# Layer norms re-pipelined over four groups, with work shared between Vector, Scalar and GpSimd and the final store folded in

A Trainium2 kernel in raw Bass, reviewed for correctness before it was run.

## The reference

~~~python
import numpy as np
import jax
import jax.numpy as jnp
def _softmax(x, axis=-1):
    return jax.nn.softmax(x, axis=axis)
def _gelu(x):
    return jax.nn.gelu(x, approximate=True)
def _silu(x):
    return jax.nn.silu(x)
def _sigmoid(x):
    return jax.nn.sigmoid(x)
def _layernorm(x, axis=-1, eps=1e-05):
    m = jnp.mean(x, axis=axis, keepdims=True)
    v = jnp.var(x, axis=axis, keepdims=True)
    return (x - m) / jnp.sqrt(v + eps)
def _scatter_add(tgt, idx, src, axis=0):
    return tgt.at[idx].add(src)
def _segment_sum(src, seg, n):
    return jax.ops.segment_sum(src, seg, n)
kernel_name = 'mk_adj_resnorm_d4_adj_r2_a52e85'
def setup_inputs(seed: int=0):
    np.random.seed(seed)
    _w = jnp.asarray
    def _rec_inputs():
        import jax
        import jax.numpy as jnp
        _gk = jax.random.key(seed)
        x = -0.000929 + 1 * jax.random.normal(jax.random.fold_in(_gk, 1), (8, 1024, 64), jnp.float32)
        _a = jax.random.bernoulli(jax.random.fold_in(_gk, 2), 0.00390625, (1024, 1024))
        _a = jnp.logical_or(_a, jnp.swapaxes(_a, -1, -2))
        _a = jnp.logical_or(_a, jnp.eye(1024, dtype=bool))
        _af = _a.astype(jnp.float32)
        adj = _af
        return (x, adj)
    x, adj = _rec_inputs()
    def _L0_gnn_setup():
        import jax, jax.numpy as jnp
        import numpy as np
        NEG_INF = -1e+16
        def gat_layer(x, graph, W, b):
            h = x @ W
            s = jnp.einsum('bnd,bmd->bnm', h, h) * graph
            s = jnp.where(s == 0.0, NEG_INF, s)
            a = jax.nn.softmax(s, axis=2)
            return jnp.einsum('bnm,bmd->bnd', a, h) + b
        key = jax.random.key(seed)
        k1, k2, k3, k4, k5, k6 = jax.random.split(key, 6)
        B, N, C_IN, HID, HEADS, C_OUT = (16, 512, 64, 128, 8, 64)
        flow_x = jax.random.normal(k1, (B, N, C_IN), dtype=jnp.float32)
        graph = jax.random.randint(k2, (N, N), 0, 2).astype(jnp.float32)
        Wh = jax.random.normal(k3, (HEADS, C_IN, HID), dtype=jnp.float32)
        bh = jax.random.normal(k4, (HEADS, HID), dtype=jnp.float32)
        W_out = jax.random.normal(k5, (HID * HEADS, C_OUT), dtype=jnp.float32)
        b_out = jax.random.normal(k6, (C_OUT,), dtype=jnp.float32)
        return {'flow_x': flow_x, 'graph': graph, 'Wh': Wh, 'bh': bh, 'W_out': W_out, 'b_out': b_out}
    _L0_gnn_all = _L0_gnn_setup()
    _L0_gnn_in = {k: v for k, v in _L0_gnn_all.items() if k in ('Wh', 'bh', 'W_out', 'b_out')}
    del _L0_gnn_all
    def _L1_gnn_setup():
        import jax, jax.numpy as jnp
        import numpy as np
        key = jax.random.key(seed)
        ks = jax.random.split(key, 5)
        B, N, IN, OUT, K, D = (32, 1024, 64, 64, 3, 16)
        x = jax.random.normal(ks[0], (B, N, IN), dtype=jnp.float32)
        A = jax.random.uniform(ks[1], (N, N), dtype=jnp.float32)
        A = A / jnp.sum(A, axis=-1, keepdims=True)
        embedding = jax.random.normal(ks[2], (N, D), dtype=jnp.float32) * 0.3
        weight = jax.random.normal(ks[3], (D, K, IN, OUT), dtype=jnp.float32) * 0.1
        bias = jax.random.normal(ks[4], (D, OUT), dtype=jnp.float32) * 0.1
        return {'x': x, 'A': A, 'embedding': embedding, 'weight': weight, 'bias': bias}
    _L1_gnn_all = _L1_gnn_setup()
    _L1_gnn_in = {k: v for k, v in _L1_gnn_all.items() if k in ('embedding', 'weight', 'bias')}
    del _L1_gnn_all
    def _L2_gnn_setup():
        import jax, jax.numpy as jnp
        import numpy as np
        MAX_STEPS = 3
        key = jax.random.key(seed)
        ks = jax.random.split(key, 7)
        B, N, D = (1, 4096, 64)
        return {'causal_vars': jax.random.normal(ks[0], (B, N, D), dtype=jnp.float32), 'adj_matrix': jax.random.uniform(ks[1], (N, N), dtype=jnp.float32), 'intervention_value': jax.random.normal(ks[2], (B, D), dtype=jnp.float32), 'W1': jax.random.normal(ks[3], (D, 2 * D), dtype=jnp.float32) * (1.0 / np.sqrt(2 * D)), 'b1': jax.random.normal(ks[4], (D,), dtype=jnp.float32) * 0.01, 'W2': jax.random.normal(ks[5], (D, D), dtype=jnp.float32) * (1.0 / np.sqrt(D)), 'b2': jax.random.normal(ks[6], (D,), dtype=jnp.float32) * 0.01, 'intervention_idx': 0}
    _L2_gnn_all = _L2_gnn_setup()
    _L2_gnn_in = {k: v for k, v in _L2_gnn_all.items() if k in ('intervention_value', 'W1', 'b1', 'W2', 'b2')}
    del _L2_gnn_all
    def _L3_gnn_setup():
        import jax, jax.numpy as jnp
        import numpy as np
        ALPHA = 0.2
        THRESHOLD = 0.5
        NEG_INF = -9000000000000000.0
        key = jax.random.key(seed)
        k_in, k_adj, k_W, k_a = jax.random.split(key, 4)
        B, N, C = (32, 512, 64)
        inp = jax.random.normal(k_in, (B, N, C), dtype=jnp.float32)
        adj = jax.random.uniform(k_adj, (N, N), dtype=jnp.float32)
        gain = 1.414
        lim_W = gain * np.sqrt(6.0 / (C + C))
        W = jax.random.uniform(k_W, (C, C), dtype=jnp.float32, minval=-lim_W, maxval=lim_W)
        lim_a = gain * np.sqrt(6.0 / (2 * C + 1))
        a = jax.random.uniform(k_a, (2 * C, 1), dtype=jnp.float32, minval=-lim_a, maxval=lim_a)
        return {'input': inp, 'adj': adj, 'W': W, 'a': a}
    _L3_gnn_all = _L3_gnn_setup()
    _L3_gnn_in = {k: v for k, v in _L3_gnn_all.items() if k in ('W', 'a')}
    del _L3_gnn_all
    return {'x': x, 'adj': adj, 'L0_gnn_Wh': _L0_gnn_in['Wh'], 'L0_gnn_bh': _L0_gnn_in['bh'], 'L0_gnn_W_out': _L0_gnn_in['W_out'], 'L0_gnn_b_out': _L0_gnn_in['b_out'], 'L1_gnn_embedding': _L1_gnn_in['embedding'], 'L1_gnn_weight': _L1_gnn_in['weight'], 'L1_gnn_bias': _L1_gnn_in['bias'], 'L2_gnn_intervention_value': _L2_gnn_in['intervention_value'], 'L2_gnn_W1': _L2_gnn_in['W1'], 'L2_gnn_b1': _L2_gnn_in['b1'], 'L2_gnn_W2': _L2_gnn_in['W2'], 'L2_gnn_b2': _L2_gnn_in['b2'], 'L3_gnn_W': _L3_gnn_in['W'], 'L3_gnn_a': _L3_gnn_in['a']}
def reference(x, adj, L0_gnn_Wh, L0_gnn_bh, L0_gnn_W_out, L0_gnn_b_out, L1_gnn_embedding, L1_gnn_weight, L1_gnn_bias, L2_gnn_intervention_value, L2_gnn_W1, L2_gnn_b1, L2_gnn_W2, L2_gnn_b2, L3_gnn_W, L3_gnn_a):
    import jax
    import jax.numpy as jnp
    def _L0_gnn_ref(flow_x, graph, Wh, bh, W_out, b_out):
        import jax, jax.numpy as jnp
        import numpy as np
        NEG_INF = -1e+16
        def gat_layer(x, graph, W, b):
            h = x @ W
            s = jnp.einsum('bnd,bmd->bnm', h, h) * graph
            s = jnp.where(s == 0.0, NEG_INF, s)
            a = jax.nn.softmax(s, axis=2)
            return jnp.einsum('bnm,bmd->bnd', a, h) + b
        heads = jax.vmap(lambda W, b: gat_layer(flow_x, graph, W, b))(Wh, bh)
        H, B, N, D = heads.shape
        cat = jnp.moveaxis(heads, 0, 2).reshape(B, N, H * D)
        x = jax.nn.leaky_relu(cat, negative_slope=0.01)
        out = gat_layer(x, graph, W_out, b_out)
        return jax.nn.leaky_relu(out, negative_slope=0.01)
    def _L1_gnn_ref(x, A, embedding, weight, bias):
        import jax, jax.numpy as jnp
        import numpy as np
        K = weight.shape[1]
        N = A.shape[-2]
        w = jnp.einsum('nd,dkio->nkio', embedding, weight)
        b = jnp.einsum('nd,do->no', embedding, bias)
        As = [jnp.eye(N, dtype=x.dtype)]
        if K > 1:
            As.append(A)
        for _ in range(2, K):
            As.append(2.0 * (A @ As[-1]) - As[-2])
        A_stack = jnp.stack(As, 0)
        x_g = jnp.einsum('knm,bmc->bnkc', A_stack, x)
        out = jnp.einsum('bnki,nkio->bno', x_g, w)
        return out + b
    def _L2_gnn_ref(causal_vars, adj_matrix, intervention_value, W1, b1, W2, b2, intervention_idx):
        import jax, jax.numpy as jnp
        import numpy as np
        MAX_STEPS = 3
        v = causal_vars.at[:, intervention_idx].set(intervention_value)
        for _ in range(MAX_STEPS):
            effects = jnp.einsum('nm,bmd->bnd', adj_matrix, v)
            h = jnp.concatenate([v, effects], axis=-1)
            h = jax.nn.relu(jnp.einsum('bnk,dk->bnd', h, W1) + b1)
            v = jnp.einsum('bnk,dk->bnd', h, W2) + b2
        return v
    def _L3_gnn_ref(input, adj, W, a):
        import jax, jax.numpy as jnp
        import numpy as np
        ALPHA = 0.2
        THRESHOLD = 0.5
        NEG_INF = -9000000000000000.0
        h = jnp.matmul(input, W)
        C = W.shape[0]
        a_src = a[:C, 0]
        a_dst = a[C:, 0]
        s_src = jnp.matmul(h, a_src)
        s_dst = jnp.matmul(h, a_dst)
        e = jax.nn.leaky_relu(s_src[:, :, None] + s_dst[:, None, :], negative_slope=ALPHA)
        mask = adj > THRESHOLD
        attention = jax.nn.softmax(jnp.where(mask[None, :, :], e, NEG_INF), axis=2)
        h_prime = jnp.matmul(attention, h)
        return jax.nn.elu(h_prime)
    x = _layernorm(x + _L0_gnn_ref(x, adj, L0_gnn_Wh, L0_gnn_bh, L0_gnn_W_out, L0_gnn_b_out), axis=-1)
    x = _layernorm(x + _L1_gnn_ref(x, adj, L1_gnn_embedding, L1_gnn_weight, L1_gnn_bias), axis=-1)
    x = _layernorm(x + _L2_gnn_ref(x, adj, L2_gnn_intervention_value, L2_gnn_W1, L2_gnn_b1, L2_gnn_W2, L2_gnn_b2, 0), axis=-1)
    x = _layernorm(x + _L3_gnn_ref(x, adj, L3_gnn_W, L3_gnn_a), axis=-1)
    return x
_drawn_inputs = setup_inputs
def setup_inputs(seed=0):
    import zlib
    import numpy as np
    out = dict(_drawn_inputs(seed))
    spreads = {}
    factors = {'L0_gnn_b_out': 27.097,
     'L1_gnn_bias': 185.553,
     'L2_gnn_intervention_value': 21.438,
     'L2_gnn_b1': 21.46,
     'L2_gnn_b2': 8.0,
     'L3_gnn_a': 3.881}
    for name, (base, spread) in spreads.items():
        noise = np.random.default_rng([zlib.crc32(name.encode()), seed]).standard_normal(out[name].shape)
        drawn = base * np.exp(spread * noise) if base else spread * noise
        out[name] = jnp.asarray(drawn.astype(out[name].dtype))
    for name, factor in factors.items():
        out[name] = (out[name] * factor).astype(out[name].dtype)
    return out
~~~

## The kernel before

This version passed the check below.

Parts that the change does not touch are left out, as marked.

~~~python
from contextlib import ExitStack
import concourse.bass as bass
from concourse import mybir
F32 = mybir.dt.float32
F32R = mybir.dt.float32r
ALU = mybir.AluOpType
ACT = mybir.ActivationFunctionType
AX = mybir.AxisListType
P = 128
B = 8
N = 1024
C = 64
HEADS = 8
HID = 128
NT = N // P
HALF = N // 2
PAIRS = B // 2
TPH = NT // 2
EMB = 16
ORDERS = 3
STEPS = 3
LEAK_HEADS = 0.01
NEG_HEADS = -1e16
NEG_EDGES = -9000000000000000.0
BIG = 3.0e38
EPS = 1e-5
# ... lines 27 to 40 left out
def constants(nc, ctx, adj):
    def sb(name, shape, dt=F32):
        return ctx.enter_context(nc.sbuf_tensor(name, shape, dt))
# ... lines 44 to 51 left out
    with ExitStack() as local:
        def sem(name):
            return local.enter_context(nc.semaphore(name))
# ... lines 55 to 75 left out
    return k
def stack_parts(block, k, source, stacked, banks, ready, stacked_mm, high_in, low_in):
    slots = len(banks)
    @block.tensor
# ... lines 80 to 91 left out
    def _(dve):
        for n in range(2 * B):
            low = stacked[C:P, n // 2, at(0, n % 2, HALF)]
            dve.wait_ge(high_in, n + 1)
            dve.tensor_tensor(low, banks[n % slots][C:P, :], low.bitcast(F32), ALU.subtract).then_inc(low_in, 1)
def prepare_heads(nc, k, x, Wh, bh, W_out, xs, head_gram, head_w, out_w, head_b, sums):
    with ExitStack() as local:
        def sb(name, shape, dt=F32):
            return local.enter_context(nc.sbuf_tensor(name, shape, dt))
        def sem(name):
            return local.enter_context(nc.semaphore(name))
# ... lines 103 to 105 left out
        banks = [local.enter_context(nc.psum_tensor(f"ph{i}", [P, HALF], F32))[:, :] for i in range(8)]
# ... lines 107 to 109 left out
        W_BANKS = HEADS // 4
# ... lines 111 to 143 left out
        def _(dve):
# ... lines 145 to 154 left out
            for g in range(W_BANKS):
# ... lines 156 to 159 left out
                dve.wait_ge(taken, W_BANKS + 2 * PAIRS + 2 * g + 1)
                dve.tensor_tensor(low, gram, high.bitcast(F32), ALU.subtract).then_inc(taken, 1)
        stack_parts(block, k,
                    lambda b, half: (x_pairs[:, b // 2, at(0, half, HALF)], k[f"dup{b % 2}"][:, :]),
                    xs, banks[4:8], lambda pe: pe.wait_ge(taken, 3 * W_BANKS + 2 * PAIRS),
                    stacked_mm, high_in, low_in)
def prepare_output_head(nc, k, sums, xs, nat):
    with ExitStack() as local:
        def sem(name):
            return local.enter_context(nc.semaphore(name))
        banks = [local.enter_context(nc.psum_tensor(f"po{i}", [P, HALF], F32))[:, :] for i in range(8)]
# ... lines 171 to 188 left out
def prepare_edges(nc, k, x_cur, W, a, nat, src_score, dst_w, x_pairs):
    with ExitStack() as local:
        def sb(name, shape, dt=F32):
            return local.enter_context(nc.sbuf_tensor(name, shape, dt))
        def sem(name):
            return local.enter_context(nc.semaphore(name))
        WIDE = P + 2
# ... lines 196 to 200 left out
        banks = [local.enter_context(nc.psum_tensor(f"pe{i}", [P, HALF], F32))[:, :] for i in range(8)]
# ... lines 202 to 260 left out
QUERY_TURN = 4
HEAD_UNITS, OUTPUT_UNITS, EDGE_UNITS = "heads", "output", "edges"
LAG_EXP, LAG_RECIP, LAG_TURN = 1, 2, 3
# ... lines 264 to 266 left out
def attention(nc, k, kind, values, res, xs=None, head_gram=None, head_w=None, out_w=None, head_b=None,
# ... lines 268 to 272 left out
    with ExitStack() as local:
        def sb(name, shape, dt=F32):
            return local.enter_context(nc.sbuf_tensor(f"{kind}_{name}", shape, dt))
        def psum(name, shape):
            return local.enter_context(nc.psum_tensor(f"{kind}_{name}", shape, F32))
        def sem(name):
            return local.enter_context(nc.semaphore(f"{kind}_{name}"))
        S = psum("S", [P, 2, N])
# ... lines 281 to 338 left out
        def _(pe):
# ... lines 340 to 358 left out
            def scores(U, u, i):
# ... lines 360 to 363 left out
                if i == QUERY_TURN + 1 and not (isinstance(U, int) and U == units - 1):
                    pe.wait_ge(q_low_in, U + 2)
                wait_count(pe, prod_in, U * NT + (i if i == QUERY_TURN else i - 1))
                for n, part in enumerate((q_high, q_low)):
                    for half in range(2):
# ... lines 369 to 371 left out
            def transposes(V, i):
                T = V * NT + i
# ... lines 374 to 380 left out
            def mixing(V, v, half, first, end):
# ... lines 382 to 389 left out
                if end == NT:
                    last.then_inc(mixed_mm, 1)
            def after(V, v, half):
                n = 2 * V + half
                pe.wait_ge(mixed_in, n + 1)
# ... lines 395 to 455 left out
        def _(dve):
            def masking(U, u, i):
                T = U * NT + i
                wait_count(dve, max_in, T - 1)
                if split:
                    dve.wait_ge(scored, T + 1)
                    dve.tensor_tensor(prod[:, i % 2, :], S[:, slot_of(u, i), :], k["graph"][:, i, :],
                                      ALU.mult).then_inc(prod_in, 1)
                else:
                    if i == 0:
# ... lines 466 to 469 left out
                    dve.tensor_scalar(prod[:, i % 2, :], dst[:, u, :], src[:, u, i:i + 1], None,
                                      ALU.add).then_inc(prod_in, 1)
            def flooring(U, i):
                T = U * NT + i
                dve.wait_ge(prod_in, T + 1)
                wait_count(dve, max_in, T - 1)
                if split:
                    dve.tensor_scalar(floor[:, i % 2, :], prod[:, i % 2, :], 0.0, NEG_HEADS,
                                      ALU.is_equal, ALU.mult).then_inc(floor_in, 1)
                else:
                    dve.scalar_tensor_tensor(out=floor[:, i % 2, :], in0=prod[:, i % 2, :], scalar=0.2,
                                             in1=prod[:, i % 2, :], op0=ALU.mult, op1=ALU.max).then_inc(floor_in, 1)
            def maximum(V, v, i):
                T = V * NT + i
                wait_count(dve, floor_in, T + 1)
                wait_apart(dve, exp_in, T - 1, dve_passed)
                if split:
                    in0, in1 = prod[:, i % 2, :], floor[:, i % 2, :]
                else:
                    in0, in1 = floor[:, i % 2, :], k["graph"][:, i, :]
                dve.tensor_tensor_reduce(neg[:, i % 2, :], in0, in1, -1.0, BIG, ALU.add, ALU.min,
                                         neg_max[:, v, i:i + 1]).then_inc(max_in, 1)
            def inverse(V, v, i):
                dve.wait_ge(exp_in, V * NT + i + 1)
                dve.reciprocal(row_inv[:, v, i:i + 1], row_sum[:, v, i:i + 1]).then_inc(inv_in, 1)
            def low_part(W, w):
                if not split:
                    return
                dve.wait_ge(q_high_in, W + 1)
                dve.tensor_tensor(q_low[w][:, :], S[:, query_slot(w), :], q_high[w][:, :].bitcast(F32),
                                  ALU.subtract).then_inc(q_low_in, 1)
            def add_heads(V):
                if kind != HEAD_UNITS:
                    return
                dve.wait_ge(out_mm, V + 1)
                dve.wait_ge(out_in, V + 1)
                dve.tensor_tensor(res[:, batch(V), :], res[:, batch(V), :], back[:, :], ALU.add).then_inc(out_in, 1)
            def unit(U, u, V, V2):
                for s in range(NT):
# ... lines 509 to 520 left out
            if kind == HEAD_UNITS:
                dve.memset(res[:, :, :], 0.0).then_inc(out_in, 1)
            low_part(0, 0)
            def tail(V, V2):
# ... lines 525 to 532 left out
        def _(act):
            def exponent(V, v, i):
                T = V * NT + i
                act.wait_ge(max_in, T + 1)
                wait_count(act, turned, 2 * (T - 3))
                act.activation(e[:, i % 4, :], neg[:, i % 2, :], ACT.Exp, bias=neg_max[:, v, i:i + 1],
                               scale=-1.0, accum_out=row_sum[:, v, i:i + 1]).then_inc(exp_in, 1)
            def take_turned(V, i):
                T, half = V * NT + i, i // TPH
# ... lines 542 to 559 left out
            def take_back(V, v, half):
                n = 2 * V + half
                if kind == HEAD_UNITS:
                    act.wait_ge(head_mm, n + 1)
                    act.activation(above[half][:, :], back[:, :], ACT.Relu, bias=b_now[v][:, 0:1])
                    act.activation(below[half][:, :], back[:, :], ACT.Relu, bias=b_now[v][:, 1:2],
                                   scale=-LEAK_HEADS).then_inc(biased, 1)
                else:
                    act.wait_ge(out_mm, n + 1)
                    out = res[:, half * TPH:(half + 1) * TPH, V, :] if isinstance(V, int) else \
                        res[:, half * TPH:(half + 1) * TPH, bass.ds(V, 1), :].rearrange("p t a c -> p t (a c)")
                    act.activation(out, back[:, 0:TPH * C].rearrange("p (t c) -> p t c", t=TPH), ACT.Copy).then_inc(out_in, 1)
            def behind(V, v, s):
# ... lines 573 to 578 left out
            def unit(U, u, V, V2):
                for s in range(NT):
                    more = not (isinstance(U, int) and U == units - 1)
                    if s == QUERY_TURN - 1 and more:
                        high_part(U + 1, 1 - u)
                    if s == 0 and V2 is not None:
                        take_back(V2, u, 1)
                    if V is not None:
                        behind(V, 1 - u, s)
                    W, same, i = lagged(U, V, s, LAG_TURN)
                    if W is not None:
                        take_turned(W, i)
                    W, same, i = lagged(U, V, s, LAG_EXP)
                    if W is not None:
                        exponent(W, u if same else 1 - u, i)
                    if s == 3 and more:
                        take_destinations(U + 1, 1 - u)
            high_part(0, 0)
            take_destinations(0, 0)
            def tail(V, V2):
                take_back(V2, 0, 1)
                for s in range(NT):
                    behind(V, 1, s)
                    if s == 0:
                        exponent(V, 1, NT - 1)
                    if s < LAG_TURN:
                        take_turned(V, s - LAG_TURN + NT)
                take_back(V, 1, 1)
            run(act, unit, tail)
        @block.gpsimd
        def _(pool):
            def normalise(V, v, i):
                wait_apart(pool, inv_in, V * NT + i + 1, pool_passed)
                pool.tensor_scalar(e[:, i % 4, :], e[:, i % 4, :], row_inv[:, v, i:i + 1], 1.0,
                                   ALU.mult, ALU.mult).then_inc(normed, 1)
            def copy(out, source):
                return pool.tensor_copy(out, source)
            def of_head(tensor, U):
                return tensor[:, U % HEADS]
            def copy_gram(W, w):
                if kind == HEAD_UNITS:
                    wait_apart(pool, q_mm, W - 1, pool_passed)
                    copy(gram[w][:, :, :], of_head(head_gram, W)).then_inc(gram_in, 1)
            def copy_head(W, w):
                if kind == HEAD_UNITS:
                    wait_apart(pool, out_mm, W - 1, pool_passed)
                    copy(w_now[w][:, :], of_head(head_w, W))
                    copy(ow_now[w][:, :], of_head(out_w, W))
                    copy(b_now[w][:, :], of_head(head_b, W)).then_inc(back_in, 1)
            def leaky(V, half):
                if kind == HEAD_UNITS:
                    pool.wait_ge(biased, 2 * V + half + 1)
                    pool.tensor_tensor(cat[half][:, :], above[half][:, :], below[half][:, :],
                                       ALU.subtract).then_inc(cat_in, 1)
            def unit(U, u, V, V2):
                for s in range(NT):
                    if s == 1 and V2 is not None:
                        leaky(V2, 1)
                    if s == AFTER0 + 2 and V is not None:
                        leaky(V, 0)
                    W, same, i = lagged(U, V, s, LAG_RECIP)
                    if W is not None:
                        normalise(W, u if same else 1 - u, i)
                    if s == 0 and not (isinstance(U, int) and U == units - 1):
                        copy_gram(U + 1, 1 - u)
                    if s == 4:
                        copy_head(U, u)
            copy_gram(0, 0)
            def tail(V, V2):
                for s in range(LAG_RECIP):
                    if s == 1:
                        leaky(V2, 1)
                    normalise(V, 1, s - LAG_RECIP + NT)
                leaky(V, 0)
                leaky(V, 1)
            run(pool, unit, tail)
        @block.sync
        def _(sync):
            def load(W, w):
                wait_count(sync, mixed_mm, 2 * (W - 1))
                sync.dma_start(val[w][:, :, :], values(batch(W))).then_inc(val_in[w], 16)
            load(0, 0)
            load(1, 1)
            with sync.Fori(2, units - 1, 2) as W:
                load(W, 0)
                load(W + 1, 1)
def layer_norm(nc, name, x_cur, res, finish, loads=()):
    GROUPS = 2
    ROWS = NT * B // GROUPS
    with ExitStack() as local:
        def sb(n, shape, dt=F32):
            return local.enter_context(nc.sbuf_tensor(f"{name}_{n}", shape, dt))
        def sem(n):
            return local.enter_context(nc.semaphore(f"{name}_{n}"))
        tmp = sb("tmp", [P, GROUPS, ROWS, C])
        mean = sb("mean", [P, GROUPS, ROWS])
        var = sb("var", [P, GROUPS, ROWS])
        std = sb("std", [P, GROUPS, ROWS])
        bias = sb("bias", [P, C])
        step, squared, rooted, centred = sem("step"), sem("squared"), sem("rooted"), sem("centred")
        if finish[0] == "elu":
            act_step, ready_for_exp = sem("act_step"), sem("ready_for_exp")
        if finish[0] == "leaky" or loads:
            loaded = sem("loaded")
        block = local.enter_context(nc.Block())
        rows = "p t b c -> p (t b) c"
        per = NT // GROUPS
        X = [x_cur[:, g * per:(g + 1) * per].rearrange(rows) for g in range(GROUPS)]
        R = [res[:, g * per:(g + 1) * per].rearrange(rows) for g in range(GROUPS)]
        def wide(a):
            return a.unsqueeze(2).broadcast_to([P, ROWS, C])
        @block.sync
        def _(sync):
            for out, source in [l for l in loads] + ([(bias[:, :], finish[1])] if finish[0] == "leaky" else []):
                sync.dma_start(out, source).then_inc(loaded, 16)
        n_loads = len(loads) + (finish[0] == "leaky")
        @block.vector
        def _(dve):
            count = [0]
            def then(ins):
                count[0] += 1
                ins.then_inc(step, 1)
                dve.wait_ge(step, count[0])
            if n_loads:
                dve.wait_ge(loaded, 16 * n_loads)
            for g in range(GROUPS):
                if finish[0] == "leaky":
                    then(dve.tensor_tensor(R[g], R[g], bias[:, :].unsqueeze(1).broadcast_to([P, ROWS, C]), ALU.add))
                    then(dve.scalar_tensor_tensor(out=R[g], in0=R[g], scalar=0.01, in1=R[g], op0=ALU.mult, op1=ALU.max))
                if finish[0] == "elu":
                    then(dve.tensor_scalar(tmp[:, g], R[g], 0.0, None, ALU.min))
                    dve.sem_inc(ready_for_exp, 1)
                    dve.wait_ge(act_step, g + 1)
                    then(dve.scalar_tensor_tensor(out=R[g], in0=R[g], scalar=0.0, in1=tmp[:, g], op0=ALU.max, op1=ALU.add))
                    then(dve.tensor_scalar(R[g], R[g], -1.0, None, ALU.add))
                then(dve.tensor_tensor(X[g], X[g], R[g], ALU.add))
                then(dve.tensor_reduce(mean[:, g], X[g], AX.X, ALU.add))
                then(dve.tensor_scalar(mean[:, g], mean[:, g], 1.0 / C, None, ALU.mult))
                then(dve.tensor_tensor(X[g], X[g], wide(mean[:, g]), ALU.subtract))
                dve.sem_inc(centred, 1)
                dve.wait_ge(squared, g + 1)
                then(dve.tensor_reduce(var[:, g], tmp[:, g], AX.X, ALU.add))
                then(dve.tensor_scalar(var[:, g], var[:, g], 1.0 / C, EPS, ALU.mult, ALU.add))
            for g in range(GROUPS):
                dve.wait_ge(rooted, g + 1)
                then(dve.reciprocal(std[:, g], std[:, g]))
                then(dve.tensor_tensor(X[g], X[g], wide(std[:, g]), ALU.mult))
        @block.scalar
        def _(act):
            for g in range(GROUPS):
                if finish[0] == "elu":
                    act.wait_ge(ready_for_exp, g + 1)
                    act.activation(tmp[:, g], tmp[:, g], ACT.Exp).then_inc(act_step, 1)
                act.wait_ge(centred, g + 1)
                act.activation(tmp[:, g], X[g], ACT.Square).then_inc(squared, 1)
            per_group = {"leaky": 2, "elu": 3, "none": 0}[finish[0]] + 6
            for g in range(GROUPS):
                act.wait_ge(step, per_group * (g + 1))
                act.activation(std[:, g], var[:, g], ACT.Sqrt).then_inc(rooted, 1)
def chebyshev(nc, k, x_cur, res, graph_t, embedding, weight, bias):
    with ExitStack() as local:
        def sb(name, shape, dt=F32):
            return local.enter_context(nc.sbuf_tensor(name, shape, dt))
        def sem(name):
            return local.enter_context(nc.semaphore(name))
        t1 = sb("t1", [P, NT, B * C])
        t2 = sb("t2", [P, NT, B * C])
        emb = sb("emb", [P, NT, EMB])
        emb_t = sb("emb_t", [EMB, NT, P])
        bias_in = sb("bias_in", [EMB, C])
        bias_now = sb("bias_now", [P, NT, C])
        w_whole = sb("w_whole", [P, ORDERS, EMB * C])
        w_part = [sb(f"w_part{i}", [P, ORDERS, EMB * C], F32R) for i in range(2)]
        joined = [sb(f"joined{i}", [P, B, ORDERS, 2, C], F32R) for i in range(2)]
        joined_t = [sb(f"joined_t{i}", [P, ORDERS, P], F32R) for i in range(2)]
        prods = w_whole[:, 0:2, :].rearrange("p a (d c) -> p a d c", c=C)
        banks = [local.enter_context(nc.psum_tensor(f"pc{i}", [P, HALF], F32))[:, :] for i in range(4)]
        y = local.enter_context(nc.psum_tensor("cheb_y", [P, 2, EMB * C], F32))
        w_in, w_high, w_low, g_turned, g_in = sem("w_inc"), sem("w_high"), sem("w_low"), sem("g_turned"), sem("g_inc")
        t_mm, t_in, e_mm, e_in = sem("t_mm"), sem("t_in"), sem("e_mmc"), sem("e_inc")
        high_in, join_in, join_mm, join_t_in = sem("high_inc"), sem("join_in"), sem("join_mm"), sem("join_t_in")
        y_mm, prod_in, sum_in = sem("y_mm"), sem("prod_inc"), sem("sum_in")
        pool_passed = sem("pool_passedc")
        block = local.enter_context(nc.Block())
        G_BANKS = NT * 2
        SOURCES = (x_cur.rearrange("p t b c -> p t (b c)"), t1, t2)
        @block.sync
        def _(sync):
            sync.dma_start(emb[:, :, :], embedding.rearrange("(t p) d -> p t d", p=P)).then_inc(w_in, 16)
            sync.dma_start(bias_in[:, :], bias).then_inc(w_in, 16)
            for order in range(ORDERS):
                for q in (0, C):
                    sync.dma_start(w_whole[q:q + C, order, :].rearrange("p (d o) -> p d o", d=EMB),
                                   weight[:, order].rearrange("d i o -> i d o")).then_inc(w_in, 16)
        @block.tensor
        def _(pe):
            for n in range(G_BANKS):
                mt, half = n // 2, n % 2
                wait_count(pe, g_in, n - 3)
                for t in range(TPH):
                    last = pe.transpose(banks[n % 4][:, at(0, t, P)], k["graph"][:, half * TPH + t, at(0, mt, P)],
                                        k["ident"][:, :])
                last.then_inc(g_turned, 1)
            pe.wait_ge(w_in, 128)
# ... lines 783 to 786 left out
            for order in range(2):
                for t in range(NT):
                    n = order * NT + t
                    wait_count(pe, t_in, n - 3 if t or not order else n)
                    for m in range(NT):
                        last = pe.matmul(banks[n % 4], graph_t[:, m, at(0, t, P)], SOURCES[order][:, m, :],
# ... lines 793 to 795 left out
            for t in range(NT):
                last = pe.matmul(y[:, 1, at(0, t, C)], emb_t[:, t, :], bias_in[:, :], start=True, stop=True)
            last.then_inc(e_mm, 1)
            pe.wait_ge(t_in, 2 * NT)
# ... lines 800 to 809 left out
            def products(t, b):
# ... lines 811 to 813 left out
                for order in range(ORDERS):
                    for part in range(2):
                        for h in range(2):
                            last = pe.matmul(y[:, b % 2, at(0, h, HALF)], joined_t[b % 2][:, order, :],
                                             w_part[part][:, order, at(0, h, HALF)],
                                             start=order + part == 0, stop=order == ORDERS - 1 and part == 1)
                last.then_inc(y_mm, 1)
            def tile(t, half, more=True):
                for b in range(B):
                    if b < B - 1:
                        turn(t, half, b + 1)
                    elif more:
                        turn(t + 1, 1 - half, 0)
                    products(t, b)
# ... lines 828 to 830 left out
            tile(0, 0)
            with pe.Fori(1, NT - 2, 2) as t:
                tile(t, 1)
                tile(t + 1, 0)
            tile(NT - 1, 1, more=False)
        @block.scalar
        def _(act):
# ... lines 838 to 854 left out
            tile(0)
            with act.Fori(1, NT) as t:
                tile(t)
        @block.gpsimd
        def _(pool):
            pool.wait_ge(w_high, 1)
            pool.tensor_tensor(w_part[1][:, :, :], w_whole[:, :, :], w_part[0][:, :, :].bitcast(F32),
                               ALU.subtract).then_inc(w_low, 1)
            pool.wait_ge(t_in, 2 * NT)
            def join(t, half):
                wait_apart(pool, join_mm, (t - 1) * B, pool_passed)
                for order, source in enumerate(SOURCES):
                    pool.tensor_copy(joined[half][:, :, order, 0, :],
                                     source[:, t, :].rearrange("p (b c) -> p b c", b=B)).then_inc(high_in, 1)
                for order, source in enumerate(SOURCES):
                    wait_apart(pool, high_in, ORDERS * t + order + 1, pool_passed)
# ... lines 871 to 888 left out
        def _(dve):
            for n in range(2 * NT):
# ... lines 891 to 894 left out
                else:
                    dve.scalar_tensor_tensor(out=t2[:, t, :], in0=banks[n % 4], scalar=2.0,
                                             in1=x_cur[:, t].rearrange("p b c -> p (b c)"),
                                             op0=ALU.mult, op1=ALU.subtract).then_inc(t_in, 1)
            dve.wait_ge(w_in, 128)
            dve.wait_ge(w_low, 1)
            def product(t, b):
# ... lines 902 to 904 left out
                dve.tensor_tensor(prods[:, b % 2], y[:, b % 2].rearrange("p (d c) -> p d c", c=C),
                                  emb[:, t, :].unsqueeze(2).broadcast_to([P, EMB, C]), ALU.mult).then_inc(prod_in, 1)
            def total(t, b):
                n = t * B + b
                dve.wait_ge(prod_in, n + 1)
                dve.tensor_reduce(res[:, t, b, :], prods[:, b % 2].rearrange("p d c -> p c d"), AX.X,
                                  ALU.add).then_inc(sum_in, 1)
            def tile(t, before):
                for b in range(B):
# ... lines 914 to 922 left out
def message_passing(nc, k, x_cur, res, graph_t, value, W1, b1, W2, b2):
    with ExitStack() as local:
        def sb(name, shape, dt=F32):
            return local.enter_context(nc.sbuf_tensor(name, shape, dt))
        def sem(name):
            return local.enter_context(nc.semaphore(name))
# ... lines 929 to 936 left out
        banks = [local.enter_context(nc.psum_tensor(f"pm{i}", [P, HALF], F32))[:, :] for i in range(8)]
# ... lines 938 to 943 left out
        SETUP = 1 + 2 * PAIRS
        KINDS = 2 * PAIRS
        @block.sync
        def _(sync):
            sync.wait_ge(cleared, 1)
            for q in range(2):
                d = slice(q * C, (q + 1) * C)
                for j, source in enumerate((W1[:, 0:C], W1[:, C:2 * C], W2)):
                    sync.dma_start(wn[d, j, d], source).then_inc(w_in, 16)
                sync.dma_start(b1c[d, :], b1.unsqueeze(1)).then_inc(w_in, 16)
                sync.dma_start(b2c[d, :], b2.unsqueeze(1)).then_inc(w_in, 16)
            sync.dma_start(b2r[:, :], b2.unsqueeze(0).broadcast_to([P, C])).then_inc(w_in, 16)
            sync.wait_ge(v_in, 1)
            sync.dma_start(v[0:1, 0, :].rearrange("p (b c) -> p b c", b=B),
                           value.unsqueeze(1).broadcast_to([1, B, C])).then_inc(v_set, 16)
        @block.gpsimd
        def _(pool):
            pool.memset(wn[:, :, :], 0.0).then_inc(cleared, 1)
        @block.tensor
        def _(pe):
# ... lines 964 to 993 left out
            def news(r, g):
# ... lines 995 to 1003 left out
                pe.matmul(t_bank[half], wtr[:, 2, :], hidden[half][:, :], start=True, stop=True).then_inc(t_mm, 1)
            def step(r):
                for g in range(KINDS + 2):
                    if g < KINDS:
# ... lines 1008 to 1010 left out
                    if g >= 2:
                        news(r, g - 2)
            step(0)
            with pe.Fori(1, STEPS) as r:
                step(r)
        @block.vector
        def _(dve):
            dve.tensor_copy(v[:, :, :], x_cur.rearrange("p t b c -> p t (b c)")).then_inc(v_in, 1)
            for g in range(SETUP):
                dve.wait_ge(turned, g + 1)
                if g == 0:
                    dve.tensor_copy(wtr[:, :, :], n_bank[0][:, 0:3 * P].rearrange("p (j n) -> p j n", j=3)).then_inc(taken, 1)
                else:
                    q = g - 1
                    dve.tensor_copy(v_t[:, q // 2, at(0, q % 2, HALF)], n_bank[g % 2]).then_inc(taken, 1)
            def step(r):
                for g in range(KINDS):
                    pair, half = g // 2, g % 2
# ... lines 1029 to 1032 left out
                    dve.tensor_tensor(v[:, half * TPH:(half + 1) * TPH, at(0, pair, P)]
                                      .rearrange("p t (b c) -> p t b c", b=2),
                                      n_bank[half].rearrange("p (t b c) -> p t b c", t=TPH, b=2),
                                      b2r[:, :].unsqueeze(1).unsqueeze(1).broadcast_to([P, TPH, 2, C]),
                                      ALU.add).then_inc(n_in, 1)
            step(0)
            with dve.Fori(1, STEPS) as r:
                step(r)
            dve.wait_ge(n_in, STEPS * KINDS)
            dve.tensor_copy(res.rearrange("p t b c -> p t (b c)"), v[:, :, :])
        @block.scalar
        def _(act):
            act.wait_ge(w_in, 16 * 11)
            def step(r):
                for g in range(KINDS + 2):
                    if g < KINDS:
# ... lines 1049 to 1052 left out
                    if 1 <= g <= KINDS:
                        half, n = (g - 1) % 2, r * KINDS + g - 1
                        act.wait_ge(h_mm, n + 1)
                        wait_count(act, t_mm, n - 1)
                        act.activation(hidden[half][:, :], h_bank[half], ACT.Relu, bias=b1c[:, 0:1]).then_inc(h_in, 1)
                    if g >= 2:
                        pair, half, n = (g - 2) // 2, g % 2, r * KINDS + g - 2
                        act.wait_ge(t_mm, n + 1)
                        act.activation(v_t[:, pair, at(0, half, HALF)], t_bank[half], ACT.Identity,
                                       bias=b2c[:, 0:1]).then_inc(t_in, 1)
            step(0)
            with act.Fori(1, STEPS) as r:
                step(r)
def graph_stack(nc, x, adj, L0_gnn_Wh, L0_gnn_bh, L0_gnn_W_out, L0_gnn_b_out, L1_gnn_embedding, L1_gnn_weight,
                L1_gnn_bias, L2_gnn_intervention_value, L2_gnn_W1, L2_gnn_b1, L2_gnn_W2, L2_gnn_b2, L3_gnn_W,
                L3_gnn_a, out):
    with ExitStack() as ctx:
        k = constants(nc, ctx, adj)
        res = ctx.enter_context(nc.sbuf_tensor("res", [P, NT, B, C], F32))[:, :, :, :]
        xv = x.rearrange("b (t p) c -> p t b c", p=P)
        sums = res.rearrange("p t b c -> p t (b c)")
        with ExitStack() as layer:
            def sb(name, shape, dt=F32):
                return layer.enter_context(nc.sbuf_tensor(name, shape, dt))
            xs = sb("xs", [P, B, N], F32R)
            gram, head_w = sb("head_gram", [P, HEADS, 2, P], F32R), sb("head_w", [P, HEADS, HID])
            out_w, head_b = sb("out_w", [P, HEADS, C]), sb("head_b", [P, HEADS, 2])
            prepare_heads(nc, k, x, L0_gnn_Wh, L0_gnn_bh, L0_gnn_W_out, xs, gram, head_w, out_w, head_b, sums)
            def x_of(b):
                if isinstance(b, int):
                    return x[b].rearrange("(t p) c -> p t c", p=P)
                return x[bass.ds(b, 1)].rearrange("a (t p) c -> p (a t) c", p=P)
            attention(nc, k, HEAD_UNITS, x_of, sums, xs, gram, head_w, out_w, head_b)
        def values_of(tensor):
            def of(b):
                if isinstance(b, int):
                    return tensor[:, :, b, :]
                return tensor[:, :, bass.ds(b, 1), :].rearrange("p t a c -> p t (a c)")
            return of
        with ExitStack() as layer:
            xs = layer.enter_context(nc.sbuf_tensor("xs2", [P, B, N], F32R))
            nat = layer.enter_context(nc.sbuf_tensor("nat2", [P, NT, B, C], F32))
            prepare_output_head(nc, k, sums, xs, nat)
            attention(nc, k, OUTPUT_UNITS, values_of(nat), res, xs)
        x_cur_t = ctx.enter_context(nc.sbuf_tensor("x_cur", [P, NT, B, C], F32))
        x_cur = x_cur_t[:, :, :, :]
        layer_norm(nc, "norm1", x_cur, res, ("leaky", L0_gnn_b_out.unsqueeze(0).broadcast_to([P, C])),
                   [(x_cur[:, t], xv[:, t]) for t in range(NT)])
        with ExitStack() as layer:
            graph_t = layer.enter_context(nc.sbuf_tensor("graph_t", [P, NT, N], F32))
            chebyshev(nc, k, x_cur, res, graph_t, L1_gnn_embedding, L1_gnn_weight, L1_gnn_bias)
            layer_norm(nc, "norm2", x_cur, res, ("none",))
            message_passing(nc, k, x_cur, res, graph_t, L2_gnn_intervention_value, L2_gnn_W1, L2_gnn_b1,
                            L2_gnn_W2, L2_gnn_b2)
            layer_norm(nc, "norm3", x_cur, res, ("none",))
        with ExitStack() as layer:
            def sb(name, shape, dt=F32):
                return layer.enter_context(nc.sbuf_tensor(name, shape, dt))
            nat = sb("nat4", [P, NT, B, C])
            src_score, dst_w, x_pairs = sb("src_score", [P, B, NT]), sb("dst_w", [P, 2, P]), sb("x_pairs4", [P, PAIRS, N])
            prepare_edges(nc, k, x_cur.rearrange("p t b c -> p t (b c)"), L3_gnn_W, L3_gnn_a, nat, src_score, dst_w, x_pairs)
            attention(nc, k, EDGE_UNITS, values_of(nat), res, src_score=src_score, dst_w=dst_w, x_pairs=x_pairs)
        layer_norm(nc, "norm4", x_cur, res, ("elu",))
        with ExitStack() as local:
            stored = local.enter_context(nc.semaphore("stored"))
            block = local.enter_context(nc.Block())
            ov = out.rearrange("b (t p) c -> p t b c", p=P)
            @block.sync
            def _(sync):
                for t in range(NT):
                    sync.dma_start(ov[:, t], x_cur[:, t]).then_inc(stored, 16)
                sync.wait_ge(stored, 16 * NT)
_INS = ['x', 'adj', 'L0_gnn_Wh', 'L0_gnn_bh', 'L0_gnn_W_out', 'L0_gnn_b_out', 'L1_gnn_embedding', 'L1_gnn_weight',
        'L1_gnn_bias', 'L2_gnn_intervention_value', 'L2_gnn_W1', 'L2_gnn_b1', 'L2_gnn_W2', 'L2_gnn_b2', 'L3_gnn_W',
        'L3_gnn_a']
def kernel(**inputs):
    import numpy as np
    import concourse.bacc as bacc
    from concourse import mybir as _mybir
    from concourse.bass_utils import run_bass_kernel_spmd
    nc = bacc.Bacc("TRN2", target_bir_lowering=False, num_devices=1)
    arrays, args = {}, []
    for name in _INS:
        a = np.ascontiguousarray(inputs[name])
        arrays[f"in_{name}"] = a
        args.append(nc.dram_tensor(f"in_{name}", a.shape, _mybir.dt.from_np(a.dtype), kind="ExternalInput").ap())
    out = nc.dram_tensor("out_0", (B, N, C), F32, kind="ExternalOutput").ap()
    graph_stack(nc, *args, out)
    r = run_bass_kernel_spmd(nc, [arrays], core_ids=[0])
    return r.results[0]["out_0"]
~~~

## The change

The layer norm between layers used to run on the Vector engine with a wait after almost every instruction. It now works on four groups of two row tiles and overlaps them: Vector does sums, centring and variance, Scalar does the squares, roots and the ELU exponentials, and GpSimd takes bias or residual adds and the last scaling of two groups. Waits name the instruction they need through a table of step numbers. The last norm also issues the output stores group by group, which replaces the separate store block.

~~~diff
--- before.py
+++ after.py
@@ -661,81 +661,144 @@
             load(1, 1)
             with sync.Fori(2, units - 1, 2) as W:
                 load(W, 0)
                 load(W + 1, 1)
-def layer_norm(nc, name, x_cur, res, finish, loads=()):
-    GROUPS = 2
+def layer_norm(nc, name, x_cur, res, finish, loads=(), stores=()):
+    GROUPS = 4
     ROWS = NT * B // GROUPS
+    ON_POOL = 2
+    kind = finish[0]
     with ExitStack() as local:
         def sb(n, shape, dt=F32):
             return local.enter_context(nc.sbuf_tensor(f"{name}_{n}", shape, dt))
         def sem(n):
             return local.enter_context(nc.semaphore(f"{name}_{n}"))
         tmp = sb("tmp", [P, GROUPS, ROWS, C])
-        mean = sb("mean", [P, GROUPS, ROWS])
+        total = sb("total", [P, GROUPS, ROWS])
         var = sb("var", [P, GROUPS, ROWS])
         std = sb("std", [P, GROUPS, ROWS])
-        bias = sb("bias", [P, C])
-        step, squared, rooted, centred = sem("step"), sem("squared"), sem("rooted"), sem("centred")
-        if finish[0] == "elu":
-            act_step, ready_for_exp = sem("act_step"), sem("ready_for_exp")
-        if finish[0] == "leaky" or loads:
-            loaded = sem("loaded")
+        step, added, squared, rooted = sem("step"), sem("added"), sem("squared"), sem("rooted")
+        if kind == "elu":
+            negative_in, exp_in, scaled, stored = sem("negative_in"), sem("exp_in"), sem("scaled"), sem("stored")
+        if kind == "leaky":
+            bias = sb("bias", [P, C])
+            bias_in, loaded = sem("bias_in"), sem("loaded")
         block = local.enter_context(nc.Block())
         rows = "p t b c -> p (t b) c"
         per = NT // GROUPS
         X = [x_cur[:, g * per:(g + 1) * per].rearrange(rows) for g in range(GROUPS)]
         R = [res[:, g * per:(g + 1) * per].rearrange(rows) for g in range(GROUPS)]
+        done = {}
         def wide(a):
             return a.unsqueeze(2).broadcast_to([P, ROWS, C])
+        @block.vector
+        def _(dve):
+            def does(what, g, ins):
+                done[what, g] = len(done) + 1
+                ins.then_inc(step, 1)
+            def after(what, g):
+                dve.wait_ge(step, done[what, g])
+            def add(g):
+                if kind == "leaky":
+                    after("leaky", g)
+                    does("add", g, dve.tensor_tensor(X[g], X[g], R[g], ALU.add))
+                elif kind == "elu":
+                    dve.wait_ge(added, g + 1)
+                    does("add", g, dve.scalar_tensor_tensor(out=X[g], in0=tmp[:, g], scalar=-1.0, in1=X[g],
+                                                            op0=ALU.add, op1=ALU.add))
+                elif g == 0:
+                    does("add", g, dve.tensor_tensor(X[g], X[g], R[g], ALU.add))
+            def sums(g):
+                if ("add", g) in done:
+                    after("add", g)
+                else:
+                    dve.wait_ge(added, g)
+                does("sum", g, dve.tensor_reduce(total[:, g], X[g], AX.X, ALU.add))
+            def centre(g):
+                after("sum", g)
+                does("centre", g, dve.scalar_tensor_tensor(out=X[g], in0=wide(total[:, g]), scalar=-1.0 / C,
+                                                           in1=X[g], op0=ALU.mult, op1=ALU.add))
+            def variance(g):
+                dve.wait_ge(squared, g + 1)
+                does("squares", g, dve.tensor_reduce(var[:, g], tmp[:, g], AX.X, ALU.add))
+                after("squares", g)
+                does("variance", g, dve.tensor_scalar(var[:, g], var[:, g], 1.0 / C, EPS, ALU.mult, ALU.add))
+            def scale(g):
+                dve.wait_ge(rooted, g + 1)
+                does("inverse", g, dve.reciprocal(std[:, g], std[:, g]))
+                if g >= ON_POOL:
+                    after("inverse", g)
+                    does("scale", g, dve.tensor_tensor(X[g], X[g], wide(std[:, g]), ALU.mult))
+            if kind == "leaky":
+                for g in range(GROUPS):
+                    dve.wait_ge(added, g + 1)
+                    does("leaky", g, dve.scalar_tensor_tensor(out=R[g], in0=R[g], scalar=LEAK_HEADS, in1=R[g],
+                                                              op0=ALU.mult, op1=ALU.max))
+                dve.wait_ge(loaded, 16 * len(loads))
+            for g in range(GROUPS + 1):
+                if g < GROUPS:
+                    add(g)
+                    sums(g)
+                if g >= 1:
+                    variance(g - 1)
+                if g < GROUPS:
+                    centre(g)
+                if g >= 2:
+                    scale(g - 2)
+            scale(GROUPS - 1)
+        @block.scalar
+        def _(act):
+            def exponent(g):
+                act.activation(tmp[:, g], R[g], ACT.Relu, scale=-1.0).then_inc(negative_in, 1)
+                act.wait_ge(negative_in, g + 1)
+                act.activation(tmp[:, g], tmp[:, g], ACT.Exp, scale=-1.0)
+                act.activation(R[g], R[g], ACT.Relu).then_inc(exp_in, 1)
+            def square(g):
+                act.wait_ge(step, done["centre", g])
+                act.activation(tmp[:, g], X[g], ACT.Square).then_inc(squared, 1)
+            def root(g):
+                act.wait_ge(step, done["variance", g])
+                act.activation(std[:, g], var[:, g], ACT.Sqrt).then_inc(rooted, 1)
+            ahead = GROUPS - 1 if kind == "elu" else 0
+            for g in range(ahead):
+                exponent(g)
+            for g in range(GROUPS):
+                square(g)
+                if kind == "elu" and g == 0:
+                    exponent(GROUPS - 1)
+                root(g)
+        @block.gpsimd
+        def _(pool):
+            if kind == "leaky":
+                pool.wait_ge(bias_in, 16)
+                for g in range(GROUPS):
+                    pool.tensor_tensor(R[g], R[g], bias[:, :].unsqueeze(1).broadcast_to([P, ROWS, C]),
+                                       ALU.add).then_inc(added, 1)
+            else:
+                for g in range(0 if kind == "elu" else 1, GROUPS):
+                    if kind == "elu":
+                        pool.wait_ge(exp_in, g + 1)
+                    pool.tensor_tensor(X[g], X[g], R[g], ALU.add).then_inc(added, 1)
+            for g in range(ON_POOL):
+                pool.wait_ge(step, done["inverse", g])
+                last = pool.tensor_tensor(X[g], X[g], wide(std[:, g]), ALU.mult)
+                if kind == "elu":
+                    last.then_inc(scaled, 1)
         @block.sync
         def _(sync):
-            for out, source in [l for l in loads] + ([(bias[:, :], finish[1])] if finish[0] == "leaky" else []):
-                sync.dma_start(out, source).then_inc(loaded, 16)
-        n_loads = len(loads) + (finish[0] == "leaky")
-        @block.vector
-        def _(dve):
-            count = [0]
-            def then(ins):
-                count[0] += 1
-                ins.then_inc(step, 1)
-                dve.wait_ge(step, count[0])
-            if n_loads:
-                dve.wait_ge(loaded, 16 * n_loads)
-            for g in range(GROUPS):
-                if finish[0] == "leaky":
-                    then(dve.tensor_tensor(R[g], R[g], bias[:, :].unsqueeze(1).broadcast_to([P, ROWS, C]), ALU.add))
-                    then(dve.scalar_tensor_tensor(out=R[g], in0=R[g], scalar=0.01, in1=R[g], op0=ALU.mult, op1=ALU.max))
-                if finish[0] == "elu":
-                    then(dve.tensor_scalar(tmp[:, g], R[g], 0.0, None, ALU.min))
-                    dve.sem_inc(ready_for_exp, 1)
-                    dve.wait_ge(act_step, g + 1)
-                    then(dve.scalar_tensor_tensor(out=R[g], in0=R[g], scalar=0.0, in1=tmp[:, g], op0=ALU.max, op1=ALU.add))
-                    then(dve.tensor_scalar(R[g], R[g], -1.0, None, ALU.add))
-                then(dve.tensor_tensor(X[g], X[g], R[g], ALU.add))
-                then(dve.tensor_reduce(mean[:, g], X[g], AX.X, ALU.add))
-                then(dve.tensor_scalar(mean[:, g], mean[:, g], 1.0 / C, None, ALU.mult))
-                then(dve.tensor_tensor(X[g], X[g], wide(mean[:, g]), ALU.subtract))
-                dve.sem_inc(centred, 1)
-                dve.wait_ge(squared, g + 1)
-                then(dve.tensor_reduce(var[:, g], tmp[:, g], AX.X, ALU.add))
-                then(dve.tensor_scalar(var[:, g], var[:, g], 1.0 / C, EPS, ALU.mult, ALU.add))
-            for g in range(GROUPS):
-                dve.wait_ge(rooted, g + 1)
-                then(dve.reciprocal(std[:, g], std[:, g]))
-                then(dve.tensor_tensor(X[g], X[g], wide(std[:, g]), ALU.mult))
-        @block.scalar
-        def _(act):
-            for g in range(GROUPS):
-                if finish[0] == "elu":
-                    act.wait_ge(ready_for_exp, g + 1)
-                    act.activation(tmp[:, g], tmp[:, g], ACT.Exp).then_inc(act_step, 1)
-                act.wait_ge(centred, g + 1)
-                act.activation(tmp[:, g], X[g], ACT.Square).then_inc(squared, 1)
-            per_group = {"leaky": 2, "elu": 3, "none": 0}[finish[0]] + 6
-            for g in range(GROUPS):
-                act.wait_ge(step, per_group * (g + 1))
-                act.activation(std[:, g], var[:, g], ACT.Sqrt).then_inc(rooted, 1)
+            if kind == "leaky":
+                sync.dma_start(bias[:, :], finish[1]).then_inc(bias_in, 16)
+                for out, source in loads:
+                    sync.dma_start(out, source).then_inc(loaded, 16)
+            for t, (out, source) in enumerate(stores):
+                g = t // per
+                if g < ON_POOL:
+                    sync.wait_ge(scaled, g + 1)
+                else:
+                    sync.wait_ge(step, done["scale", g])
+                sync.dma_start(out, source).then_inc(stored, 16)
+            if stores:
+                sync.wait_ge(stored, 16 * len(stores))
 def chebyshev(nc, k, x_cur, res, graph_t, embedding, weight, bias):
     with ExitStack() as local:
         def sb(name, shape, dt=F32):
             return local.enter_context(nc.sbuf_tensor(name, shape, dt))
@@ -1111,18 +1174,10 @@
             nat = sb("nat4", [P, NT, B, C])
             src_score, dst_w, x_pairs = sb("src_score", [P, B, NT]), sb("dst_w", [P, 2, P]), sb("x_pairs4", [P, PAIRS, N])
             prepare_edges(nc, k, x_cur.rearrange("p t b c -> p t (b c)"), L3_gnn_W, L3_gnn_a, nat, src_score, dst_w, x_pairs)
             attention(nc, k, EDGE_UNITS, values_of(nat), res, src_score=src_score, dst_w=dst_w, x_pairs=x_pairs)
-        layer_norm(nc, "norm4", x_cur, res, ("elu",))
-        with ExitStack() as local:
-            stored = local.enter_context(nc.semaphore("stored"))
-            block = local.enter_context(nc.Block())
-            ov = out.rearrange("b (t p) c -> p t b c", p=P)
-            @block.sync
-            def _(sync):
-                for t in range(NT):
-                    sync.dma_start(ov[:, t], x_cur[:, t]).then_inc(stored, 16)
-                sync.wait_ge(stored, 16 * NT)
+        ov = out.rearrange("b (t p) c -> p t b c", p=P)
+        layer_norm(nc, "norm4", x_cur, res, ("elu",), stores=[(ov[:, t], x_cur[:, t]) for t in range(NT)])
 _INS = ['x', 'adj', 'L0_gnn_Wh', 'L0_gnn_bh', 'L0_gnn_W_out', 'L0_gnn_b_out', 'L1_gnn_embedding', 'L1_gnn_weight',
         'L1_gnn_bias', 'L2_gnn_intervention_value', 'L2_gnn_W1', 'L2_gnn_b1', 'L2_gnn_W2', 'L2_gnn_b2', 'L3_gnn_W',
         'L3_gnn_a']
 def kernel(**inputs):
~~~

## The check

The check is the build for the chip, then a run in the instruction-level simulator with its race detector on. The run must end, and the outputs must be finite and agree with the reference within bounds. The ways it can end:

A. it passes
B. a data race: two accesses to the same memory (SBUF, PSUM or DRAM) that nothing orders, a PSUM bank conflict among them
C. a semaphore race: a wait that different increments can meet, or an increment or clear that is not ordered with a wait and can change what the wait sees
D. deadlock or hang: instructions wait on each other for ever, whether the build finds the cycle, the simulator stops, or the run times out
E. NaN or inf turns up in an output or on the way
F. wrong values: finite, but they differ from the reference by more than the check allows
G. a read of memory that was never written or still holds another tile's data, or an access out of bounds
H. the build refuses the kernel: no space, an operand or instruction that the hardware rules do not allow, or a check of the builder such as low-precision accumulation
I. the chip stops the program with an error

## The review, before the run

**Step numbers.** `done[what, g] = len(done) + 1` evaluates the right side first, and every key is used once. Entry n is therefore the nth Vector increment of `step`. Only Vector increments `step`, in order, so `wait_ge(step, done[...])` means that this instruction has completed. Scalar, GpSimd and sync read `done` while they are traced. The Vector body stands first, so the table is full if bodies are traced in written order.

**Leaky (norm1).**
- GpSimd waits `bias_in` 16, adds the bias to `R[g]` and increments `added` four times. Vector waits `added` at g+1 before the in-place leaky.
- `loaded` is waited at 16·8 = 128, all eight loads, before the first read of `X`.
- `add` waits for its own leaky through `after("leaky", g)`.

**None (norm2, norm3).** Vector adds group 0. GpSimd adds groups 1 to 3, so `added` reaches g after group g. `dve.wait_ge(added, g)` matches that.

**ELU (norm4).**
- Scalar writes `tmp = Relu(-R)`, waits `negative_in`, then does the exponential in place. The in-place `Relu` on `R` carries `exp_in`.
- The Exp itself has no increment and relies on in-order completion. The attention code that passed does the same with `above`, `below` and `biased`.
- Vector reads `tmp` after `added`, which GpSimd raises only after `exp_in`, so the chain is transitive.
- The value is relu(R) + X, then tmp − 1 + X, which is x + elu(R).

**Buffers used again.**
- `tmp[:, g]` is overwritten by Square only after `done["centre", g]`, which follows the Vector read in `add`.
- `total`, `var` and `std` have a wait between each write and read: sum before centre, squares before variance, variance before the square root, `rooted` before the reciprocal, inverse before scaling.
- GpSimd scales `X[0]` and `X[1]` after `done["inverse", g]`. That implies Square has finished reading `X[g]`.
- Groups are disjoint, 1024 floats per partition each, so GpSimd and Vector never meet in the same bytes.

**Deadlock, ELU trip by trip.**
- Scalar runs exponents 0 to 2, square 0, exponent 3, root 0, square 1, and so on.
- Vector trip 1 needs squared 1, which needs only centre 0.
- Trip 2 needs `added` 3 (exponent 2), squared 2 (after root 0, whose variance 0 was done in trip 1) and rooted 1.
- Trip 3 needs `added` 4 from exponent 3, which waits on nothing later than centre 0. It also needs squared 3 and rooted 2.
- Trip 4 needs squared 4 and rooted 3; the last scale needs rooted 4. No cycle appears. The other kinds drop the exponents and are looser.

**Stores.** `per` is 2, so t = 0..3 wait `scaled` 1, 1, 2, 2 and t = 4..7 wait the Vector scales of groups 2 and 3. Sync then waits 128 on `stored`.

**Shapes and space.** `tmp` is still 16 KiB per partition, and `bias` is now allocated for one kind only. `wide(total[:, g])` is [128, 16, 64] with a zero inner step, two free dimensions, like the other operands. All operands start at partition 0, so the quadrant rule for two SBUF inputs is met. No GpSimd instruction touches PSUM.

**Numerics.** Scaling the sum by −1/64 and adding it is the same centring. `LEAK_HEADS` is 0.01. Variance plus EPS, square root and reciprocal are unchanged.

**Least trust: the block boundary.** In the leaky and none kinds GpSimd's last multiplies carry no increment, and the last Vector scale is no longer waited on. `message_passing` already ended with an unsignalled `dve.tensor_copy(res...)`, and the output attention ended with a Scalar write of `res` that the next block read on Vector. Those passed, so the block end orders the last compute work of Vector and Scalar. That GpSimd is treated alike is inferred. The new first reads of `res` by GpSimd and Scalar rest on the same boundary.

Chances: A 87%, B 5%, C 2%, D 1%, E 0.5%, F 1%, G 0.5%, H 2.5%, I 0.5%.

Forecast: A.

## The result

The version passed the check.

## Which parts matter

Each of these was run through the same check:

- the change without its part at lines 1115 to 1124 (from `layer_norm(nc, "norm4", x_cur, res, ("elu",))`) of the kernel before: passed the check

## Why

**Step numbers.** `done[what, g] = len(done) + 1` gives the nth Vector increment of `step` the number n, and only Vector increments `step`. Counted for the ELU kind:

| Trip | Instructions and numbers |
|---|---|
| 0 | add 1, sum 2, centre 3 |
| 1 | add 4, sum 5, squares 0 at 6, variance 0 at 7, centre 8 |
| 2 | add 9, sum 10, squares 1 at 11, variance 1 at 12, centre 13, inverse 0 at 14 |
| 3 | add 15, sum 16, squares 2 at 17, variance 2 at 18, centre 19, inverse 1 at 20 |
| 4 | squares 3 at 21, variance 3 at 22, inverse 2 at 23, scale 2 at 24 |
| after the loop | inverse 3 at 25, scale 3 at 26 |

The other engines look these numbers up while they are traced, so the Vector body has to fill the table first. It now stands before the scalar, gpsimd and sync bodies. If bodies are traced as written, a sync body left in front, as before the change, would find no `done["scale", g]` (not run).

**Reuse of `tmp`.** In the ELU kind `tmp[:, g]` holds first the exponential, then the squares. Vector's `add` reads the exponential, and Scalar writes the squares only after `act.wait_ge(step, done["centre", g])`, which follows that add. For group 0, waiting on a number below the add's would let Square overwrite the exponential while it is read (not run).

**Two engines on `X[g]`.** GpSimd's add is followed by `.then_inc(added, 1)`, and Vector waits before it reads. In the "none" kind GpSimd starts at group 1, so `dve.wait_ge(added, g)` is the right count. With `g + 1`, group 3 would wait for 4 where only 3 increments exist, and Vector would hang (not run).

GpSimd's final multiply waits for `done["inverse", g]`. That instruction follows Vector's wait on `squared`, so Square has finished reading `X[g]`.

**No cycle.** On Vector, `add(3)` stands before `centre(3)` in trip 3, and needs `added` at 4, hence exponent 3. On Scalar, exponent 3 stands right after square 0, whose wait is on step 3 in trip 0.

Had it been placed after square 3, Scalar would wait in `root(2)` for variance 2, before reaching exponent 3. Vector would wait in `add(3)` for that exponent, and neither could move (not run).

**Numbers.** `Relu(-R)` followed by `Exp` with `scale=-1.0` keeps the exponent's argument at or below zero, and `relu(R) + X + (tmp - 1)` is x plus elu. Centring by `-1.0 / C` times the sum is the old subtraction of the mean.

**Stores and the block end.** With `per` equal to 2, the stores for t = 0 to 3 wait for `scaled` 1, 1, 2, 2. The rest wait for steps 24 and 26.

The run without the part at lines 1115 to 1124 bears on the boundary. It keeps the separate store block, whose first DMAs read `x_cur` with no wait on `scaled` or `step`, and it passed. So the block end orders GpSimd's and Vector's last multiplies before the next block's DMAs, in the simulator. In that run GpSimd's multiplies still carry `scaled`, which nothing waits on. Norms 1 to 3 lean on the same boundary with GpSimd's last multiplies carrying no increment: after norm2, the first Vector instruction of `message_passing`, `dve.tensor_copy(v[:, :, :], ...)`, reads `x_cur` with no wait, and the full version passed.

**Not settled.** Both ways of storing pass, so the runs do not show that any single wait in the folded store is needed. No run removes a wait inside the norm, so those arguments rest on reading the code together with the two clean passes.

## On a chip

The pass does not show on silicon that the `exp_in` increment on the later Scalar `Relu` covers the preceding `Exp`, which has no increment of its own, or that the block end covers GpSimd's unsignalled multiplies. For the first, the Trainium skill's PSUM page says that Scalar's queue is strictly first in, first out and that an increment attached to an engine instruction fires on its completion; for the second, nothing shown reaches the chip.

## The review in hindsight

The forecast was right. Much of it rested on the ELU deadlock walk, above all "Trip 3 needs `added` 4 from exponent 3, which waits on nothing later than centre 0". The reuse of `tmp` was closed by the wait on `done["centre", g]`.

The boundary named as least trusted, "That GpSimd is treated alike is inferred", is now backed, in the simulator, by the copy that follows norm2 with no wait and by the run that kept the separate store block.

One line was too broad: "Groups are disjoint, 1024 floats per partition each, so GpSimd and Vector never meet in the same bytes." Both engines do touch the same `X[g]`: GpSimd adds or scales it, Vector sums and centres it. What keeps them apart is `added` and `done["inverse", g]`, not disjoint groups. The review cites both waits elsewhere, so the conclusion stands.

## What to carry to other kernels

When waits after every instruction are replaced by numbered waits on one semaphore, check that a single engine increments it and write the numbers out for each variant of the code. For every buffer that takes on a second role, find the wait that follows its last reader in the first role. Where work is skewed across engines, list each engine's order and check that no producer stands behind a wait on something its own consumer yields later. If an engine's last work carries no increment, ask what the block end orders; a variant whose next block reads that data with no wait tests it in the simulator, not on a chip.
